# A change to a kernel

A Trainium2 kernel in raw Bass. Each change is traced through the code before it is run; then its result is given, and at the end why.

## The inputs

From the reference program:

~~~python
kernel_name = 'mk_conv_seq_d2_conv_nchw1024_r2_ce673d'
~~~

The reference program's inputs, by name, type and shape:

~~~text
x: float32 [32, 512, 14, 14]
L0_conv_w1: float32 [128, 512, 1, 1]
L0_conv_b1: float32 [128]
L0_conv_g1: float32 [128]
L0_conv_be1: float32 [128]
L0_conv_w2: float32 [128, 128, 3, 3]
L0_conv_b2: float32 [128]
L0_conv_g2: float32 [128]
L0_conv_be2: float32 [128]
L0_conv_w3: float32 [512, 128, 1, 1]
L0_conv_b3: float32 [512]
L0_conv_g3: float32 [512]
L0_conv_be3: float32 [512]
L0_conv_residual_scale: float32 [1]
L1_conv_w1: float32 [128, 512, 1, 1]
L1_conv_w2: float32 [128, 128, 3, 3]
L1_conv_w3: float32 [512, 128, 1, 1]
L1_conv_bias1b: float32 [1]
L1_conv_bias2a: float32 [1]
L1_conv_bias2b: float32 [1]
L1_conv_bias3a: float32 [1]
L1_conv_bias3b: float32 [1]
L1_conv_rscale: float32 [1]
L1_conv_rbias: float32 [1]
~~~

## The kernel

This version passes the check below. Parts that the changes do not touch are left out, as marked.

~~~python
from contextlib import ExitStack
import concourse.bass as bass
from concourse import mybir
F32 = mybir.dt.float32
F32R = mybir.dt.float32r
BF16 = mybir.dt.bfloat16
ALU = mybir.AluOpType
ACT = mybir.ActivationFunctionType
AXIS = mybir.AxisListType
P = 128
IMAGES, CHANNELS, H, W = 32, 512, 14, 14
CT = CHANNELS // P
QI = 4
Q = IMAGES // QI
U = 2 * Q
RW = QI * W
HALF = H // 2
N = HALF * RW
NQ = 2 * N
TAPS = 9
U3 = 12
WT = CT + TAPS + CT
BANK = 512
BANKS = 8
EPS = 1e-5
TINY = 1e-30
COUNT = float(IMAGES * H * W)
XQ = 4
XS = 4
CHUNKS = Q * NQ // P
BATCHES = -(-CHUNKS // 4)
B1, G1, BE1, B2, G2, BE2, B3, G3, BE3, NPAR = 0, 1, 2, 3, 4, 5, 6, 10, 14, 18
RES_SCALE, RSCALE, RBIAS, BIAS1B, BIAS2A, BIAS2B, BIAS3A, BIAS3B, NSC = 0, 1, 2, 3, 4, 5, 6, 7, 8
def build(nc, x_in, w0_in, w1_in, par_in, scal_in, out):
    with ExitStack() as ctx:
        at = -(-nc.sbuf_base // 32) * 32
        def region(size):
            nonlocal at
            start = at
            at += size
            return start
        XB = 4 * CT * N
        x_at = region(U * XB)
# ... lines 44 to 51 left out
        def place(name, shape, dtype, offset):
            return nc.alloc_sbuf_tensor_at(name, shape, dtype, offset=offset)
        x = place("x", [P, U, CT, N], F32, x_at)
        y = place("y", [P, Q, NQ], F32, y_at)
# ... lines 56 to 58 left out
        VB = 4 * 4 * N
        VK = ("vf", "vh")
        v0f, v0l, v0h = ([place(f"{n}0_{b}", [P, 4, N], d, work_at + (2 * b + k) * VB) for b in range(2)]
                         for n, d, k in (("vf", F32, 0), ("vl", F32R, 0), ("vh", F32R, 1)))
        PB = 4 * 2 * (HALF + 1) * RW
        a1p = [place(f"a1p_{b}", [P, 2, (HALF + 1) * RW], F32, work_at + 4 * VB + b * PB) for b in range(2)]
# ... lines 65 to 73 left out
        z = place("z", [P, CT * P], F32, work_at + 3 * 4 * 8 * P)
        xh = place("xh", [P, CT, NQ], F32R, work_at)
        xl = place("xl", [P, CT, NQ], F32R, work_at + 2 * XB)
        t1p = a1p[0]
        v_at = work_at + 4 * XB + PB
        v_places = (v_at, y_at)
        vf, vl, vh = ([place(f"{n}1_{b}", [P, 4, N], d, v_places[b] + k * VB) for b in range(2)]
                      for n, d, k in (("vf", F32, 0), ("vl", F32R, 0), ("vh", F32R, 1)))
        t2_at = v_at + 2 * VB
        t2f = place("t2f", [P, NQ], F32, t2_at)
        t2h = place("t2h", [P, NQ], F32R, t2_at + 4 * NQ)
        t2l = place("t2l", [P, NQ], F32R, t2_at + 8 * NQ)
        a2h = place("a2h", [P, NQ], F32R, t2_at + 12 * NQ)
        a2l = place("a2l", [P, NQ], F32R, t2_at + 16 * NQ)
        assert t2_at + 20 * NQ <= work_at + 56896 and raw3_at + 4 * (CT + 3) * P <= t2_at + 12 * NQ
        def halves(name, n, offset):
            return (place(name + "h", [P, n, P], F32R, offset), place(name + "l", [P, n, P], F32R, offset + 4 * n * P))
        wa0, wa1 = halves("wa0", CT, wa_at), halves("wa1", CT, wa_at)
        wu0, wu1 = halves("wu0", U3, wu_at), halves("wu1", U3, wu_at)
        wc, wd = halves("wc", CT, wc_at), halves("wd", CT, wd_at)
        us0 = place("us0", [P, 2, 3 * P], F32, wu_at + 4 * (U3 + 6) * P)
        def small(name, *shape, dtype=F32):
            nonlocal small_at
            n = 1
            for d in shape:
                n *= d
            t = place(name, [P, *shape], dtype, small_at)
            small_at += 32 * -(-4 * n // 32)
            return t
        par, scal = small("par", NPAR), small("scal", NSC)
        stats = small("stats", U, 6)
# ... lines 105 to 110 left out
        mean3, square3 = small("mean3", CT), small("square3", CT)
        asum, amean = small("asum", Q), small("amean", 1)
        half_g = small("half_g", 2 + CT)
        sp = small("sp", 8)
# ... lines 115 to 118 left out
        ps = ctx.enter_context(nc.psum_tensor("ps", [P, BANKS, BANK], F32))
        def sem(name):
            return ctx.enter_context(nc.semaphore(name))
# ... lines 122 to 140 left out
        sp_ready, sp_exp, sp_log = sem("sp_ready"), sem("sp_exp"), sem("sp_log")
        a2_act, a2_pool, pool_relu, asum_ready = (sem(n) for n in ("a2_act", "a2_pool", "pool_relu", "asum_ready"))
        turned, th_ready, tl_ready, moments_done = (sem(n) for n in ("turned", "th_ready", "tl_ready", "moments_done"))
        hh_ready, smat_ready, t_done, z_ready, q_done, m3_done = (
            sem(n) for n in ("hh_ready", "smat_ready", "t_done", "z_ready", "q_done", "m3_done"))
        a2h_ready, a2l_ready, a_done, s_ready, x1_ready = (
            sem(n) for n in ("a2h_ready", "a2l_ready", "a_done", "s_ready", "x1_ready"))
        xh_ready, xl_ready, b_done, t1_ready, v_ready = (
            sem(n) for n in ("xh_ready", "xl_ready", "b_done", "t1_ready", "v_ready"))
        vh_ready, vl_ready, m_done, ta_ready, tb_ready = (
            sem(n) for n in ("vh_ready", "vl_ready", "m_done", "ta_ready", "tb_ready"))
        t2_ready, t2h_ready, t2l_ready, d_done, sum_ready, y_ready = (
            sem(n) for n in ("t2_ready", "t2h_ready", "t2l_ready", "d_done", "sum_ready", "y_ready"))
        block = ctx.enter_context(nc.Block())
        def y_unit(u):
            return y[:, u // 2, (u % 2) * N:(u % 2 + 1) * N]
        def x_quad(q, c):
            return x[:, 2 * q:2 * q + 2, c, :]
        def flat(ap):
            return ap.rearrange("p a b -> p (a b)")
        def pair(ap):
            return ap.rearrange("p (k n) -> p k n", k=2)
        def padded(buf):
            return buf[:, :, :]
        def even_odd(buf):
            return buf[:, 0, 0:N], buf[:, 1, RW:RW + N]
        def into_padded(buf):
            start = flat(buf[:, :, :])
            step = (HALF + 1) * RW + RW
            return bass.AP(tensor=start.tensor, offset=start.offset, ap=[list(start.ap[0]), [step, 2], [1, N]])
        POOL_RELU = (2, 4, 6)
        ACT_RELU = tuple(q for q in range(Q) if q not in POOL_RELU)
        def quads_of(batch):
            return min((4 * batch + 4) * P - 1, CHUNKS * P - 1) // NQ + 1
        def chunks(batch):
            return range(4 * batch, min(4 * batch + 4, CHUNKS))
        def slot_a(q, c):
            return 2 * (c % 2) if q < 3 else 0
        def slot_d(q, c):
            return 2 * (c % 2) if q >= Q - 3 else 2
        @block.sync
        def _(sync):
            def load_x(u):
                sync.dma_start(x[:, u, :, :], x_in[:, u, :, :]).then_inc(x_loaded[u % XQ], 16)
# ... lines 185 to 191 left out
                sync.wait_ge(x0_loaded[c], 16)
            load_x(XQ)
            for u in range(XQ + 1, U):
                sync.wait_ge(x_loaded[u % XQ], 16 * ((u - 1) // XQ if u % XQ == 0 else u // XQ))
                load_x(u)
            sync.wait_ge(xl0_ready, U - 2)
            sync.wait_ge(conv1_done, U)
            sync.dma_start(raw3[:, :, :], w0_in[:, CT + TAPS:WT]).then_inc(w03_loaded, 16)
            sync.dma_start(raw1[:, :, :], w1_in).then_inc(w1_loaded, 16)
            for q in range(Q):
                if q < Q - 1:
                    sync.wait_ge(y_ready, 2 * q + 2)
                    sync.dma_start(out[:, 2 * q:2 * q + 2, :, :], x[:, 2 * q:2 * q + 2, :, :]).then_inc(out_stored, 16)
                else:
                    for c in range(CT):
                        sync.wait_ge(y_ready, 2 * q + c + 1)
                        sync.dma_start(out[:, 2 * q:2 * q + 2, c, :], x_quad(q, c)).then_inc(out_stored, 16)
            sync.wait_ge(out_stored, 16 * (Q - 1 + CT))
        @block.gpsimd
        def _(pool):
            steps = [0]
            def chain(instruction):
                steps[0] += 1
                instruction.then_inc(pool_done, 1)
                pool.wait_ge(pool_done, steps[0])
            def split_low(low, full, high):
                return nc.gpsimd.tensor_tensor(low, full, high.bitcast(F32), ALU.subtract)
            pool.wait_ge(conv1_done, U)
            chain(nc.gpsimd.memset(ident[:, :], 1.0))
            nc.gpsimd.affine_select(ident[:, :], ident[:, :], [[-1, P]], ALU.is_equal, 0.0, base=0, channel_multiplier=1).then_inc(ident_ready, 1)
            pool.wait_ge(bn_ready, 2)
            pool.wait_ge(y2_ready, Q)
            for q in POOL_RELU:
                nc.gpsimd.tensor_scalar(y[:, q, :], y[:, q, :], scale2[:, 0:1], shift2[:, 0:1], ALU.mult, ALU.add).then_inc(pool_relu, 1)
                pool.wait_ge(pool_relu, POOL_RELU.index(q) + 1)
                nc.gpsimd.tensor_scalar(y[:, q, :], y[:, q, :], 0.0, None, ALU.max).then_inc(a2_pool, 1)
            pool.wait_ge(wch_ready, 1)
            split_low(wc[1][:, :, :], raw3[:, :, :], wc[0][:, :, :]).then_inc(wcl_ready, 1)
            pool.wait_ge(wah_ready, 1)
            split_low(wa1[1][:, :, :], raw1[:, 0:CT, :], wa1[0][:, :, :]).then_inc(wb_ready, 1)
            g0, g1, g2 = (flat(raw1[:, CT + 3 * i:CT + 3 * i + 3, :]) for i in range(3))
            chain(nc.gpsimd.tensor_tensor(us1[:, 0], g0, g2, ALU.add))
            chain(nc.gpsimd.tensor_tensor(us1[:, 1], us1[:, 0], g1, ALU.subtract))
            chain(nc.gpsimd.tensor_tensor(us1[:, 0], us1[:, 0], g1, ALU.add))
            outer = raw1[:, CT:CT + TAPS, :].rearrange("p (a b) n -> p a b n", a=3)[:, 0:3:2]
            uh_outer = wu1[0][:, 0:6, :].rearrange("p (a b) n -> p a b n", a=2)
            ul_outer = wu1[1][:, 0:6, :].rearrange("p (a b) n -> p a b n", a=2)
            nc.gpsimd.tensor_copy(uh_outer, outer)
            chain(nc.gpsimd.tensor_copy(wu1[0][:, 6:12, :].rearrange("p b n -> p (b n)"), flat(us1[:, :, :])))
            nc.gpsimd.tensor_tensor(ul_outer, outer, uh_outer.bitcast(F32), ALU.subtract)
            nc.gpsimd.tensor_tensor(wu1[1][:, 6:12, :].rearrange("p b n -> p (b n)"), flat(us1[:, :, :]),
                                    wu1[0][:, 6:12, :].rearrange("p b n -> p (b n)").bitcast(F32), ALU.subtract).then_inc(wb_ready, 1)
            pool.wait_ge(wdh_ready, 1)
            split_low(wd[1][:, :, :], raw1[:, CT + TAPS:WT, :], wd[0][:, :, :]).then_inc(wb_ready, 1)
        @block.scalar
        def _(act):
            act.dma_start(par[:, :], par_in).then_inc(par_loaded, 16)
            act.dma_start(scal[:, :], scal_in.rearrange("(a n) -> a n", a=1).to_broadcast([P, NSC])).then_inc(par_loaded, 16)
            act.wait_ge(one_ready, 1)
            nc.scalar.activation(std[:, 0:1], one[:, 0:1], ACT.Sqrt)
            act.wait_ge(w0_loaded, 16)
            nc.scalar.activation(wa0[0][:, :, :], raw[:, 0:CT], ACT.Copy).then_inc(w1h_ready, 1)
            def split_high(u):
                act.wait_ge(x_loaded[u % XQ], 16 * (u // XQ if u % XQ == 0 else u // XQ + 1))
                if u >= XS:
                    act.wait_ge(conv1_done, u - XS + 1)
                nc.scalar.activation(xs0[u % XS][0][:, :, :], x[:, u, :, :], ACT.Copy).then_inc(xh0_ready, 1)
            def evacuate1(u):
                act.wait_ge(conv1_done, u + 1)
                nc.scalar.activation(y_unit(u), ps[:, u % XS, 0:N], ACT.Copy).then_inc(y1_ready, 1)
            for c in range(CT):
# ... lines 263 to 279 left out
            def square_root(n, w=1):
                act.wait_ge(var_ready, n)
                nc.scalar.activation(std[:, 0:w], var_eps[:, 0:w], ACT.Sqrt).then_inc(std_ready, 1)
# ... lines 283 to 286 left out
            def normalise1(q):
                if q >= 2:
                    act.wait_ge(v0_ready, 2 * (q - 1))
                nc.scalar.activation(into_padded(a1p[q % 2]), pair(y[:, q, :]), ACT.Relu,
                                     bias=shift1[:, 0:1], scale=scale1[:, 0:1]).then_inc(a1_ready, 1)
            def v0_high(q, k):
                act.wait_ge(v0_ready, 2 * q + k + 1)
                part = slice(2 * k, 2 * k + 2)
                nc.scalar.activation(v0h[q % 2][:, part, :], v0f[q % 2][:, part, :], ACT.Copy).then_inc(v0h_ready, 1)
            def evacuate2(q):
                act.wait_ge(conv2_done, 4 * q + 2)
                bank = 4 * (q % 2)
                nc.scalar.activation(y[:, q, N:NQ], ps[:, bank, 0:N], ACT.Copy, scale=-1.0)
                nc.scalar.activation(y[:, q, 0:N], ps[:, bank + 1, 0:N], ACT.Copy).then_inc(y2a_ready, 1)
            act.wait_ge(pad_ready, 2)
            normalise1(0)
# ... lines 303 to 305 left out
            for q in range(Q):
# ... lines 307 to 320 left out
                if q == 4:
                    act.wait_ge(w03_loaded, 16)
                    nc.scalar.activation(wc[0][:, :, :], raw3[:, :, :], ACT.Copy).then_inc(wch_ready, 1)
                if q == 5:
                    act.wait_ge(w1_loaded, 16)
                    nc.scalar.activation(wd[0][:, :, :], raw1[:, CT + TAPS:WT, :], ACT.Copy).then_inc(wdh_ready, 1)
                if q == 6:
                    nc.scalar.activation(wa1[0][:, :, :], raw1[:, 0:CT, :], ACT.Copy).then_inc(wah_ready, 1)
            square_root(2)
            act.wait_ge(bn_ready, 2)
            act.wait_ge(y2_ready, Q)
            def normalise2(q):
                nc.scalar.activation(y[:, q, :], y[:, q, :], ACT.Relu, bias=shift2[:, 0:1], scale=scale2[:, 0:1],
                                     accum_out=asum[:, q:q + 1]).then_inc(a2_act, 1)
            def turned_high(i):
                act.wait_ge(turned, i + 1)
                if i >= 3:
                    act.wait_ge(moments_done, i - 2)
                k = len(chunks(i))
                nc.scalar.activation(at3[i % 3][:, 0:k, 0:P], ps[:, i % 4, 0:k * P].rearrange("p (k n) -> p k n", k=k), ACT.Copy).then_inc(th_ready, 1)
# ... lines 341 to 350 left out
            def high_a2(q):
                if q in POOL_RELU:
                    act.wait_ge(a2_pool, POOL_RELU.index(q) + 1)
                else:
                    act.wait_ge(a2_act, ACT_RELU.index(q) + 1)
                if q > 0:
                    act.wait_ge(a_done, CT * q)
                nc.scalar.activation(a2h[:, :], y[:, q, :], ACT.Copy).then_inc(a2h_ready, 1)
            act.wait_ge(moments_done, BATCHES)
            nc.scalar.activation(hh[:, :], ps[:, 4, 0:P], ACT.Copy).then_inc(hh_ready, 1)
# ... lines 361 to 363 left out
            def relu1(q, c):
                act.wait_ge(s_ready, CT * q + c + 1)
                nc.scalar.activation(x_quad(q, c), x_quad(q, c), ACT.Relu, bias=shift3[:, c:c + 1]).then_inc(x1_ready, 1)
            def high_x(q, k):
                act.wait_ge(x1_ready, CT * q + 2 * k + 2)
                if q > 0:
                    act.wait_ge(b_done, q)
                part = slice(2 * k, 2 * k + 2)
                nc.scalar.activation(xh[:, part, :].rearrange("p c (u n) -> p c u n", u=2),
                                     x[:, 2 * q:2 * q + 2, part, :].rearrange("p u c n -> p c u n"), ACT.Copy).then_inc(xh_ready, 1)
            def fill_t1(q):
                act.wait_ge(b_done, q + 1)
                if q > 0:
                    act.wait_ge(v_ready, 2 * q)
                nc.scalar.activation(into_padded(t1p), ps[:, 0:2, 0:N], ACT.Identity, bias=bias_t1[:, 0:1]).then_inc(t1_ready, 1)
            def high_v(q, k):
                act.wait_ge(v_ready, 2 * q + k + 1)
                part = slice(2 * k, 2 * k + 2)
                nc.scalar.activation(vh[q % 2][:, part, :], vf[q % 2][:, part, :], ACT.Copy).then_inc(vh_ready, 1)
            def evacuate_m(q):
                act.wait_ge(m_done, 4 * q + 2)
                if q > 0:
                    act.wait_ge(t2l_ready, q)
                nc.scalar.activation(t2f[:, N:NQ], ps[:, 4, 0:N], ACT.Copy, scale=-1.0)
                nc.scalar.activation(t2f[:, 0:N], ps[:, 5, 0:N], ACT.Copy).then_inc(ta_ready, 1)
            def high_t2(q):
                act.wait_ge(t2_ready, q + 1)
                if q > 0:
                    act.wait_ge(d_done, CT * q)
                nc.scalar.activation(t2h[:, :], t2f[:, :], ACT.Identity, bias=bias_t2[:, 0:1]).then_inc(t2h_ready, 1)
            def finish(q, k):
                act.wait_ge(sum_ready, CT * q + CT)
                unit = x[:, 2 * q + k, :, :]
                nc.scalar.activation(unit, unit, ACT.Relu, bias=bias_y[:, 0:1]).then_inc(y_ready, 1)
            def finish_last(c):
                act.wait_ge(sum_ready, CT * (Q - 1) + c + 1)
                nc.scalar.activation(x_quad(Q - 1, c), x_quad(Q - 1, c), ACT.Relu, bias=bias_y[:, 0:1]).then_inc(y_ready, 1)
# ... lines 401 to 430 left out
        def _(dve):
            steps = [0]
            def chain(instruction):
                steps[0] += 1
                instruction.then_inc(dve_done, 1)
                dve.wait_ge(dve_done, steps[0])
# ... lines 437 to 440 left out
            def split_low(u):
                dve.wait_ge(xh0_ready, u)
                nc.vector.tensor_tensor(xs0[u % XS][1][:, :, :], x[:, u, :, :], xs0[u % XS][0][:, :, :].bitcast(F32),
                                        ALU.subtract).then_inc(xl0_ready, 1)
            def gather1(u):
                dve.wait_ge(y1_ready, u + 1)
                nc.vector.bn_stats(stats[:, u, :], y_unit(u)).then_inc(stats_done, 1)
# ... lines 448 to 450 left out
            dve.wait_ge(par_loaded, 32)
            for i, c in enumerate((G1, G2)):
                nc.vector.tensor_scalar(half_g[:, i:i + 1], par[:, c:c + 1], -0.5, None, ALU.mult).then_inc(half_ready, 1)
            for u in range(1, U - 1):
                split_low(u)
                if u >= 2:
                    gather1(u - 2)
                if u == 3:
                    dve.wait_ge(w0u_loaded, 16)
                    g0, g1, g2 = (flat(raw[:, CT + 3 * i:CT + 3 * i + 3, :]) for i in range(3))
                    nc.vector.tensor_tensor(us0[:, 0], g0, g2, ALU.add).then_inc(us0_ready, 1)
                    dve.wait_ge(us0_ready, 1)
                    nc.vector.tensor_tensor(us0[:, 1], us0[:, 0], g1, ALU.subtract).then_inc(us0_ready, 1)
                    dve.wait_ge(us0_ready, 2)
                    nc.vector.tensor_tensor(us0[:, 0], us0[:, 0], g1, ALU.add).then_inc(us0_ready, 1)
            for c in range(CT):
                dve.wait_ge(x15h_ready, c + 1)
# ... lines 468 to 473 left out
            def scale_shift(n, w, half_gamma, beta, scale, shift):
                dve.wait_ge(std_ready, n)
                chain(nc.vector.reciprocal(r0[:, 0:w], std[:, 0:w]))
                nc.vector.tensor_tensor(gr[:, 0:w], r0[:, 0:w], half_gamma, ALU.mult)
                chain(nc.vector.tensor_tensor(vrr[:, 0:w], r0[:, 0:w], var_eps[:, 0:w], ALU.mult))
                chain(nc.vector.tensor_tensor(vrr[:, 0:w], vrr[:, 0:w], r0[:, 0:w], ALU.mult))
                chain(nc.vector.scalar_tensor_tensor(scale, vrr[:, 0:w], -3.0, gr[:, 0:w], ALU.add, ALU.mult))
                dve.wait_ge(mean_ready, n)
                chain(nc.vector.tensor_tensor(r0[:, 0:w], mean_off[:, 0:w], scale, ALU.mult))
                nc.vector.tensor_tensor(shift, beta, r0[:, 0:w], ALU.subtract).then_inc(bn_ready, 1)
                dve.wait_ge(bn_ready, n)
            def batch_norm(n, bias, half_gamma, beta, scale, shift):
                chain(nc.vector.bn_aggr(mv[:, :], stats[:, :, :].rearrange("p g s -> p (g s)")))
                nc.vector.tensor_scalar(var_eps[:, 0:1], mv[:, 1:2], EPS, None, ALU.add).then_inc(var_ready, 1)
                nc.vector.scalar_tensor_tensor(mean_off[:, 0:1], mv[:, 0:1], bias, bias, ALU.add, ALU.subtract).then_inc(mean_ready, 1)
                scale_shift(n, 1, half_gamma, beta, scale, shift)
            def col(c, w=1):
                return par[:, c:c + w]
            dve.wait_ge(half_ready, 2)
            dve.wait_ge(stats_done, U)
# ... lines 494 to 497 left out
            def transform(sums, rows, k, done):
                if k == 0:
                    nc.vector.tensor_tensor(sums[:, 0:2, :], padded(rows)[:, :, 0:N], padded(rows)[:, :, RW:RW + N], ALU.subtract).then_inc(done, 1)
                else:
                    even, odd = even_odd(rows)
                    nc.vector.tensor_tensor(sums[:, 2, :], even, odd, ALU.add)
                    nc.vector.tensor_tensor(sums[:, 3, :], odd, even, ALU.subtract).then_inc(done, 1)
            def v0_sums(q):
                dve.wait_ge(a1_ready, q + 1)
                if q >= 2:
                    dve.wait_ge(conv2_done, 4 * (q - 1))
                transform(v0f[q % 2], a1p[q % 2], 0, v0_ready)
                transform(v0f[q % 2], a1p[q % 2], 1, v0_ready)
            def v0_low(q, k):
                dve.wait_ge(v0h_ready, 2 * q + k + 1)
                part = slice(2 * k, 2 * k + 2)
                nc.vector.tensor_tensor(v0l[q % 2][:, part, :], v0f[q % 2][:, part, :], v0h[q % 2][:, part, :].bitcast(F32),
                                        ALU.subtract).then_inc(v0l_ready, 1)
            def twice(ap):
                return ap.unsqueeze(1).broadcast_to([P, 2, N])
            def y2_sum(q):
                dve.wait_ge(conv2_done, 4 * q + 3)
                dve.wait_ge(y2a_ready, q + 1)
                nc.vector.scalar_tensor_tensor(pair(y[:, q, :]), twice(ps[:, 4 * (q % 2) + 2, 0:N]), 0.5, pair(y[:, q, :]),
                                               ALU.mult, ALU.add).then_inc(y2b_ready, 1)
            def y2_last(q):
                dve.wait_ge(conv2_done, 4 * q + 4)
                dve.wait_ge(y2b_ready, q + 1)
                m = ps[:, 4 * (q % 2) + 3, 0:N]
                nc.vector.scalar_tensor_tensor(y[:, q, 0:N], m, 0.5, y[:, q, 0:N], ALU.mult, ALU.add)
                nc.vector.scalar_tensor_tensor(y[:, q, N:NQ], m, -0.5, y[:, q, N:NQ], ALU.mult, ALU.add).then_inc(y2_ready, 1)
            def y2_stats(q):
                dve.wait_ge(y2_ready, q + 1)
                for u in (2 * q, 2 * q + 1):
                    nc.vector.bn_stats(stats[:, u, :], y_unit(u)).then_inc(stats_done, 1)
# ... lines 533 to 540 left out
            def sc(c):
                return scal[:, c:c + 1]
            nc.vector.scalar_tensor_tensor(sp[:, 0:1], s_, -1.0, s_, ALU.mult, ALU.max).then_inc(sp_ready, 1)
            for q in range(Q):
                if q > 0:
# ... lines 546 to 550 left out
                    y2_stats(q - 1)
                if q + 1 < Q:
                    v0_low(q + 1, 0)
                y2_sum(q)
                if q == 1:
                    dve.wait_ge(sp_exp, 1)
                    nc.vector.tensor_scalar(sp[:, 2:3], sp[:, 1:2], 1.0, None, ALU.add).then_inc(sp_ready, 1)
                    dve.wait_ge(sp_ready, 2)
                    chain(nc.vector.tensor_scalar(sp[:, 4:5], sp[:, 2:3], -1.0, TINY, ALU.add, ALU.add))
                    chain(nc.vector.reciprocal(sp[:, 5:6], sp[:, 4:5]))
                if q == 2:
                    dve.wait_ge(sp_log, 1)
                    chain(nc.vector.scalar_tensor_tensor(sp[:, 6:7], sp[:, 3:4], TINY, sp[:, 5:6], ALU.add, ALU.mult))
                    chain(nc.vector.tensor_tensor(sp[:, 4:5], sp[:, 6:7], sp[:, 1:2], ALU.mult))
                    chain(nc.vector.scalar_tensor_tensor(sp[:, 7:8], s_, 0.0, sp[:, 4:5], ALU.max, ALU.add))
                    nc.vector.tensor_scalar(g3s[:, :], par[:, G3:G3 + CT], sp[:, 7:8], None, ALU.mult)
                    chain(nc.vector.tensor_scalar(be3s[:, :], par[:, BE3:BE3 + CT], sp[:, 7:8], None, ALU.mult))
                    chain(nc.vector.tensor_scalar(half_g[:, 2:2 + CT], g3s[:, :], -0.5, None, ALU.mult))
                if q == 3:
                    nc.vector.tensor_tensor(bias_t1[:, :], sc(BIAS1B), sc(BIAS2A), ALU.add)
                    nc.vector.tensor_tensor(bias_t2[:, :], sc(BIAS2B), sc(BIAS3A), ALU.add)
                    chain(nc.vector.scalar_tensor_tensor(bias_y[:, :], sc(BIAS3B), sc(RSCALE), sc(RBIAS), ALU.mult, ALU.add))
            y2_last(Q - 1)
            y2_stats(Q - 1)
            dve.wait_ge(stats_done, 2 * U)
            batch_norm(2, col(B2), half_g[:, 1:2], col(BE2), scale2[:, :], shift2[:, :])
            def turned_low(i):
                dve.wait_ge(th_ready, i + 1)
                k = len(chunks(i))
                nc.vector.tensor_tensor(at3[i % 3][:, 0:k, P:2 * P], ps[:, i % 4, 0:k * P].rearrange("p (k n) -> p k n", k=k),
                                        at3[i % 3][:, 0:k, 0:P].bitcast(F32), ALU.subtract).then_inc(tl_ready, 1)
            for i in range(BATCHES):
                turned_low(i)
                for j, q in enumerate(POOL_RELU):
                    if i == 4 * j + 2:
                        dve.wait_ge(a2_pool, j + 1)
                        nc.vector.reduce_sum(asum[:, q:q + 1], y[:, q, :], AXIS.X).then_inc(asum_ready, 1)
            dve.wait_ge(a2_act, len(ACT_RELU))
            dve.wait_ge(asum_ready, len(POOL_RELU))
            chain(nc.vector.reduce_sum(amean[:, :], asum[:, :], AXIS.X))
            nc.vector.tensor_scalar(amean[:, :], amean[:, :], 1.0 / COUNT, None, ALU.mult).then_inc(asum_ready, 1)
            dve.wait_ge(hh_ready, 1)
            nc.vector.scalar_tensor_tensor(smat[:, :], ps[:, 4, P:2 * P], 2.0, hh[:, :], ALU.mult, ALU.add).then_inc(smat_ready, 1)
            def low_a2(q):
                dve.wait_ge(a2h_ready, q + 1)
                if q > 0:
                    dve.wait_ge(a_done, CT * q)
                nc.vector.tensor_tensor(a2l[:, :], y[:, q, :], a2h[:, :].bitcast(F32), ALU.subtract).then_inc(a2l_ready, 1)
            low_a2(0)
            dve.wait_ge(t_done, 1)
            nc.vector.tensor_tensor(z[:, :], ps[:, 5, :], flat(raw3[:, :, :]), ALU.mult).then_inc(z_ready, 1)
            dve.wait_ge(m3_done, 1)
            chain(nc.vector.tensor_copy(mean3[:, :], ps[:, 6, 0:CT]))
            nc.vector.tensor_tensor(square3[:, :], mean3[:, :], mean3[:, :], ALU.mult)
            chain(nc.vector.tensor_tensor(mean3[:, :], mean3[:, :], col(B3, CT), ALU.add))
            nc.vector.tensor_tensor(mean_off[:, :], mean3[:, :], col(B3, CT), ALU.subtract).then_inc(mean_ready, 1)
            dve.wait_ge(mean_ready, 3)
            dve.wait_ge(q_done, 1)
            chain(nc.vector.scalar_tensor_tensor(var_eps[:, :], ps[:, 7, 0:CT], 1.0 / COUNT, square3[:, :], ALU.mult, ALU.subtract))
            nc.vector.tensor_scalar(var_eps[:, :], var_eps[:, :], 0.0, EPS, ALU.max, ALU.add).then_inc(var_ready, 1)
            scale_shift(3, CT, half_g[:, 2:2 + CT], be3s[:, :], scale3[:, :], shift3[:, :])
            def sum1(q, c):
                dve.wait_ge(a_done, CT * q + c + 1)
                bank = slot_a(q, c)
                nc.vector.scalar_tensor_tensor(x_quad(q, c), ps[:, bank:bank + 2, 0:N], scale3[:, c:c + 1], x_quad(q, c),
                                               ALU.mult, ALU.add).then_inc(s_ready, 1)
            def low_x(q, c):
                dve.wait_ge(xh_ready, 2 * q + c // 2 + 1)
                nc.vector.tensor_tensor(pair(xl[:, c, :]), x_quad(q, c), pair(xh[:, c, :]).bitcast(F32), ALU.subtract).then_inc(xl_ready, 1)
            def v_sums(q, k):
                if k == 0:
                    dve.wait_ge(t1_ready, q + 1)
                    if q >= 2:
                        dve.wait_ge(m_done, 4 * (q - 1))
                    if q == 0:
                        dve.wait_ge(wb_ready, 3)
                transform(vf[q % 2], t1p, k, v_ready)
            def v_low(q, k):
                dve.wait_ge(vh_ready, 2 * q + k + 1)
                part = slice(2 * k, 2 * k + 2)
                nc.vector.tensor_tensor(vl[q % 2][:, part, :], vf[q % 2][:, part, :], vh[q % 2][:, part, :].bitcast(F32),
                                        ALU.subtract).then_inc(vl_ready, 1)
            def t2_sum(q):
                dve.wait_ge(m_done, 4 * q + 3)
                dve.wait_ge(ta_ready, q + 1)
                nc.vector.scalar_tensor_tensor(pair(t2f[:, :]), twice(ps[:, 6, 0:N]), 0.5, pair(t2f[:, :]), ALU.mult, ALU.add).then_inc(tb_ready, 1)
            def t2_last(q):
                dve.wait_ge(m_done, 4 * q + 4)
                dve.wait_ge(tb_ready, q + 1)
                nc.vector.scalar_tensor_tensor(t2f[:, 0:N], ps[:, 7, 0:N], 0.5, t2f[:, 0:N], ALU.mult, ALU.add)
                nc.vector.scalar_tensor_tensor(t2f[:, N:NQ], ps[:, 7, 0:N], -0.5, t2f[:, N:NQ], ALU.mult, ALU.add).then_inc(t2_ready, 1)
            def low_t2(q):
                dve.wait_ge(t2h_ready, q + 1)
                nc.vector.scalar_tensor_tensor(t2l[:, :], t2f[:, :], bias_t2[:, 0:1], t2h[:, :].bitcast(F32), ALU.add, ALU.subtract).then_inc(t2l_ready, 1)
            def sum2(q, c):
                dve.wait_ge(d_done, CT * q + c + 1)
                bank = slot_d(q, c)
                nc.vector.scalar_tensor_tensor(x_quad(q, c), ps[:, bank:bank + 2, 0:N], scal[:, RSCALE:RSCALE + 1], x_quad(q, c),
                                               ALU.mult, ALU.add).then_inc(sum_ready, 1)
            for t in range(-3, Q + 1):
                a, b, v, m, d = t + 3 < Q, 0 <= t + 2 < Q, 0 <= t + 1 < Q, 0 <= t < Q, 0 <= t - 1 < Q
# ... lines 652 to 684 left out
                    sum2(t - 1, 3)
                if b:
                    low_x(t + 2, 3)
                if t + 4 < Q:
                    low_a2(t + 4)
        @block.tensor
        def _(pe):
            def keep_warm(count, bank):
                for _ in range(count):
                    nc.tensor.matmul(ps[:, bank, 0:N], warm[:, 0:P], warm[:, :], start=True, stop=True)
            def three(bank, w, t, h, l, start, stop):
                for i, (a, v) in enumerate(((w[0], h), (w[0], l), (w[1], h))):
                    last = nc.tensor.matmul(ps[:, bank, 0:N], a[:, t, :], v, start=start and i == 0, stop=stop and i == 2)
                return last
            def by_tile(bank, split, ready):
                for c in range(CT):
                    pe.wait_ge(ready, c + 1)
                    h, l = split[0][:, c, :], split[1][:, c, :]
                    for i, (a, v) in enumerate(((wa0[0], h), (wa0[1], h), (wa0[0], l))):
                        last = nc.tensor.matmul(ps[:, bank, 0:N], a[:, c, :], v, start=c + i == 0, stop=c == CT - 1 and i == 2)
                return last
            pe.wait_ge(warm_ready, 1)
            keep_warm(10, BANKS - 1)
            pe.wait_ge(w1l_ready, 1)
            by_tile(0, xs0[0], x0l_ready).then_inc(conv1_done, 1)
            for u in range(1, U - 1):
                pe.wait_ge(xl0_ready, u)
                if u >= XS:
                    pe.wait_ge(y1_ready, u - XS + 1)
                for c in range(CT):
                    last = three(u % XS, wa0, c, xs0[u % XS][0][:, c, :], xs0[u % XS][1][:, c, :], c == 0, c == CT - 1)
                last.then_inc(conv1_done, 1)
            pe.wait_ge(y1_ready, U - XS)
            by_tile(XS - 1, xs0[XS - 1], x15l_ready).then_inc(conv1_done, 1)
            keep_warm(28, BANKS - 1)
            WINDOW = (1, 0, 2)
            def by_row(ap):
                return ap.rearrange("p (j w) -> p j w", w=RW)
            def window(bank, wu, k, dw, part, v, start, stop):
                a, b = max(1 - dw, 0) * QI, max(dw - 1, 0) * QI
                return nc.tensor.matmul(by_row(ps[:, bank, 0:N])[:, :, a:RW - b], wu[part][:, TILE[k] + dw, :], by_row(v[:, k, :])[:, :, b:RW - a],
                                        start=start, stop=stop)
            TILE = (3, 0, 6, 9)
            def product(bank, wu, k, h, l):
                for i, dw in enumerate(WINDOW):
                    for j, (part, v) in enumerate(((0, h), (0, l), (1, h))):
                        last = window(bank + k, wu, k, dw, part, v, i + j == 0, i + j == 4)
                return last
            pe.wait_ge(u0l_ready, 1)
            pe.wait_ge(v0h_ready, 1)
            for k in range(2):
                for dw in WINDOW:
                    for part in range(2):
                        window(k, wu0, k, dw, part, v0h[0], dw == 1 and part == 0, False)
            pe.wait_ge(v0l_ready, 1)
            for k in range(2):
                for dw in WINDOW:
                    last = window(k, wu0, k, dw, 0, v0l[0], False, dw == WINDOW[-1])
                last.then_inc(conv2_done, 1)
            pe.wait_ge(u0l_ready, 2)
            for q in range(Q):
                for k in range(0 if q > 0 else 2, 4):
                    pe.wait_ge(v0l_ready, 2 * q + k // 2 + 1)
                    if k == 0 and q > 1:
                        pe.wait_ge(y2_ready, q - 1)
                    product(4 * (q % 2), wu0, k, v0h[q % 2], v0l[q % 2]).then_inc(conv2_done, 1)
            pe.wait_ge(y2_ready, Q - 1)
            keep_warm(22, 0)
            def turn(i):
                last_quad = quads_of(i)
                pe.wait_ge(a2_act, sum(q < last_quad for q in ACT_RELU))
                if last_quad > POOL_RELU[0]:
                    pe.wait_ge(a2_pool, sum(q < last_quad for q in POOL_RELU))
                if i >= 4:
                    pe.wait_ge(tl_ready, i - 3)
                for k, j in enumerate(chunks(i)):
                    last = nc.tensor.transpose(ps[:, i % 4, k * P:(k + 1) * P], y[:, :, :].rearrange("p q n -> p (q n)")[:, j * P:(j + 1) * P], ident[:, :])
                last.then_inc(turned, 1)
            def moments(i):
                pe.wait_ge(tl_ready, i + 1)
                for k, j in enumerate(chunks(i)):
                    last = nc.tensor.matmul(ps[:, 4, 0:2 * P], at3[i % 3][:, k, 0:P], at3[i % 3][:, k, :], start=j == 0, stop=j == CHUNKS - 1)
                last.then_inc(moments_done, 1)
            pe.wait_ge(y2_ready, Q)
            pe.wait_ge(ident_ready, 1)
            for i in range(BATCHES):
                turn(i)
                if i >= 2:
                    moments(i - 2)
            moments(BATCHES - 2)
            moments(BATCHES - 1)
            def conv_a(q, c):
                bank = slot_a(q, c)
                for k in range(2):
                    part = slice(k * N, k * N + N)
                    last = three(bank + k, wc, c, a2h[:, part], a2l[:, part], True, True)
                last.then_inc(a_done, 1)
            def wait_a(q, c):
                if c == 0:
                    pe.wait_ge(a2l_ready, q + 1)
                if q < 3:
                    if CT * q + c - 1 > 0:
                        pe.wait_ge(s_ready, CT * q + c - 1)
                    if q == 2 and c == 0:
                        pe.wait_ge(t1_ready, 1)
                else:
                    pe.wait_ge(s_ready, CT * q + c)
                    if c == 0:
                        pe.wait_ge(t1_ready, q - 1)
            pe.wait_ge(asum_ready, len(POOL_RELU) + 1)
            for c in range(CT):
                last = nc.tensor.matmul(ps[:, 6, c:c + 1], raw3[:, c, :], amean[:, :], start=True, stop=True)
            last.then_inc(m3_done, 1)
            pe.wait_ge(smat_ready, 1)
            nc.tensor.matmul(ps[:, 5, :], smat[:, :], flat(raw3[:, :, :]), start=True, stop=True).then_inc(t_done, 1)
            pe.wait_ge(wcl_ready, 1)
            wait_a(0, 0)
            conv_a(0, 0)
            pe.wait_ge(z_ready, 1)
            for c in range(CT):
                last = nc.tensor.matmul(ps[:, 7, c:c + 1], z[:, c * P:(c + 1) * P], one[:, :], start=True, stop=True)
            last.then_inc(q_done, 1)
            conv_a(0, 1)
            keep_warm(6, 5)
            def conv_b(q):
                pe.wait_ge(wb_ready, 1)
                pe.wait_ge(s_ready, min(CT * (q + 2), CT * Q) if q > 0 else 2 * CT)
                for c in range(CT):
                    pe.wait_ge(xl_ready, CT * q + c + 1)
                    for k in range(2):
                        part = slice(k * N, k * N + N)
                        last = three(k, wa1, c, xh[:, c, part], xl[:, c, part], c == 0, c == CT - 1)
                last.then_inc(b_done, 1)
            def conv_m(q, k):
                if q == 0 and k == 0:
                    pe.wait_ge(wb_ready, 2)
                pe.wait_ge(vl_ready, 2 * q + k // 2 + 1)
                if q > 0:
                    if k < 2:
                        pe.wait_ge(ta_ready, q)
                    elif k == 2:
                        pe.wait_ge(tb_ready, q)
                    else:
                        pe.wait_ge(t2_ready, q)
                product(4, wu1, k, vh[q % 2], vl[q % 2]).then_inc(m_done, 1)
            def conv_d(q, c):
                if q == 0 and c == 0:
                    pe.wait_ge(wb_ready, 3)
                if c == 0:
                    pe.wait_ge(t2l_ready, q + 1)
                if q < Q - 3:
                    if q == 0 and c == 0:
                        pe.wait_ge(s_ready, CT * 3)
                    else:
                        pe.wait_ge(sum_ready, CT * q + c)
                elif q == Q - 3:
                    pe.wait_ge(sum_ready, CT * q + max(c - 1, 0))
                    if c == 0:
                        pe.wait_ge(t1_ready, Q)
                else:
                    pe.wait_ge(sum_ready, CT * q + c - 1)
                bank = slot_d(q, c)
                for k in range(2):
                    part = slice(k * N, k * N + N)
                    last = three(bank + k, wd, c, t2h[:, part], t2l[:, part], True, True)
                last.then_inc(d_done, 1)
            for t in range(-3, Q + 1):
                for c in range(CT):
                    if 0 <= t < Q:
                        conv_m(t, c)
                    if t + 3 < Q and not (t == -3 and c < 2):
                        wait_a(t + 3, c)
                        conv_a(t + 3, c)
                    if 0 <= t - 1 < Q:
                        conv_d(t - 1, c)
                if 0 <= t + 2 < Q:
                    conv_b(t + 2)
def kernel(x, L0_conv_w1, L0_conv_b1, L0_conv_g1, L0_conv_be1, L0_conv_w2, L0_conv_b2, L0_conv_g2, L0_conv_be2,
           L0_conv_w3, L0_conv_b3, L0_conv_g3, L0_conv_be3, L0_conv_residual_scale, L1_conv_w1, L1_conv_w2,
           L1_conv_w3, L1_conv_bias1b, L1_conv_bias2a, L1_conv_bias2b, L1_conv_bias3a, L1_conv_bias3b,
           L1_conv_rscale, L1_conv_rbias):
    import numpy as np
    import concourse.bacc as bacc
    from concourse.bass_utils import run_bass_kernel_spmd
    def weights(w1, w2, w3):
        a = np.asarray(w1).reshape(P, CT, P).transpose(2, 1, 0)
        b = np.asarray(w2).reshape(P, P, TAPS).transpose(1, 2, 0)
        c = np.asarray(w3).reshape(CT, P, P).transpose(2, 0, 1)
        return np.ascontiguousarray(np.concatenate([a, b, c], axis=1))
    def columns(*vectors):
        return np.ascontiguousarray(np.concatenate([np.asarray(v).reshape(-1, P).T for v in vectors], axis=1))
    arrays = {
        "x_dram": np.ascontiguousarray(np.asarray(x).reshape(Q, QI, CT, P, HALF, 2, W).transpose(3, 0, 5, 2, 4, 6, 1)).reshape(P, U, CT, N),
        "w0_dram": weights(L0_conv_w1, L0_conv_w2, L0_conv_w3),
        "w1_dram": weights(L1_conv_w1, L1_conv_w2, L1_conv_w3),
        "par_dram": columns(L0_conv_b1, L0_conv_g1, L0_conv_be1, L0_conv_b2, L0_conv_g2, L0_conv_be2,
                            L0_conv_b3, L0_conv_g3, L0_conv_be3),
        "scal_dram": np.concatenate([np.asarray(v) for v in (
            L0_conv_residual_scale, L1_conv_rscale, L1_conv_rbias, L1_conv_bias1b, L1_conv_bias2a,
            L1_conv_bias2b, L1_conv_bias3a, L1_conv_bias3b)]),
    }
    nc = bacc.Bacc("TRN2", target_bir_lowering=False, num_devices=1)
    args = [nc.dram_tensor(n, a.shape, mybir.dt.from_np(a.dtype), kind="ExternalInput").ap() for n, a in arrays.items()]
    out = nc.dram_tensor("out_dram", (P, U, CT, N), F32, kind="ExternalOutput").ap()
    build(nc, *args, out)
    r = run_bass_kernel_spmd(nc, [arrays], core_ids=[0])
    y = r.results[0]["out_dram"].reshape(P, Q, 2, CT, HALF, W, QI).transpose(1, 6, 3, 0, 4, 2, 5)
    return np.ascontiguousarray(y).reshape(IMAGES, CHANNELS, H, W)
~~~

## The check

Each version is built for the chip and then run in the instruction-level simulator with its race detector on. The run must end, and the outputs must be finite and agree with the reference within bounds. A version can fail by a data race, a semaphore race, a deadlock, NaN or inf, wrong values, a read of memory that it has not written, or a refusal by the build. The simulator fills memory that was never written with NaN and refuses most reads of bytes that still belong to an earlier tile.

## Change 1, to the kernel above

~~~diff
--- before.py
+++ after.py
@@ -224,7 +224,6 @@
             for q in POOL_RELU:
                 nc.gpsimd.tensor_scalar(y[:, q, :], y[:, q, :], scale2[:, 0:1], shift2[:, 0:1], ALU.mult, ALU.add).then_inc(pool_relu, 1)
                 pool.wait_ge(pool_relu, POOL_RELU.index(q) + 1)
-                nc.gpsimd.tensor_scalar(y[:, q, :], y[:, q, :], 0.0, None, ALU.max).then_inc(a2_pool, 1)
             pool.wait_ge(wch_ready, 1)
             split_low(wc[1][:, :, :], raw3[:, :, :], wc[0][:, :, :]).then_inc(wcl_ready, 1)
             pool.wait_ge(wah_ready, 1)
@@ -583,8 +582,8 @@
                 turned_low(i)
                 for j, q in enumerate(POOL_RELU):
                     if i == 4 * j + 2:
-                        dve.wait_ge(a2_pool, j + 1)
-                        nc.vector.reduce_sum(asum[:, q:q + 1], y[:, q, :], AXIS.X).then_inc(asum_ready, 1)
+                        dve.wait_ge(pool_relu, j + 1)
+                        nc.vector.tensor_scalar(y[:, q, :], y[:, q, :], 0.0, 0.0, ALU.max, ALU.add, asum[:, q:q + 1]).then_inc(a2_pool, 1)
             dve.wait_ge(a2_act, len(ACT_RELU))
             dve.wait_ge(asum_ready, len(POOL_RELU))
             chain(nc.vector.reduce_sum(amean[:, :], asum[:, :], AXIS.X))
~~~

### Trace

1. The diff, hunk by hunk.
- Hunk 1 (GpSimd): removes `tensor_scalar(y[:, q, :], y[:, q, :], 0.0, None, ALU.max).then_inc(a2_pool, 1)` for q = 2, 4, 6. It touches `y` and `a2_pool`; the waits on `pool_relu` stay.
- Hunk 2 (VectorE, loop over `BATCHES`): the wait on `a2_pool` becomes `wait_ge(pool_relu, j + 1)`. The `reduce_sum` with `then_inc(asum_ready, 1)` becomes an in-place max on `y[:, q, :]` with accumulator `asum[:, q:q + 1]` and `then_inc(a2_pool, 1)`. It touches `y`, `asum`, `pool_relu`, `a2_pool`, `asum_ready`.

2. Numbers. RW = 56, HALF = 7, N = 392, NQ = 784, Q = 8. CHUNKS = 8·784/128 = 49 and BATCHES = 13. `quads_of(i)` = min(512(i+1) − 1, 6271) // 784 + 1:
- i = 0: 511 → 1; i = 1: 1023 → 2; i = 2: 1535 → 2; i = 3: 2047 → 3
- i = 5: 3071 → 4; i = 6: 3583 → 5
- i = 8: 4607 → 6; i = 9: 5119 → 7; i = 10: 5631 → 8; i = 12: 6271 → 8

3. `a2_pool`, waits on TensorE. `turn(i)` waits for `sum(q < last_quad for q in POOL_RELU)` once `last_quad > 2`. That is 1 from i = 3, 2 from i = 6 and 3 from i = 9. The increments now come from VectorE after `turned_low(i)` at `i == 4 * j + 2`, so at i = 2, 6 and 10.

4. Can increment 1 arrive before `turn(3)` needs it? It follows `turned_low(2)`, which waits `th_ready >= 3`. That comes from `turned_high(2)`, which waits `turned >= 3`, given by `turn(2)`. With `quads_of(2)` = 2, `turn(2)` has no wait on `a2_pool`. GpSimd gives `pool_relu` 1 after `bn_ready >= 2` and `y2_ready >= Q`, both incremented by VectorE ahead of this loop. The first increment is reachable, and `turn(3)` proceeds.

5. `turn(4)` and `turn(5)` need `a2_pool >= 1` and `tl_ready >= 1`, `>= 2`. VectorE supplies these from `turned_low(0)` and `turned_low(1)`, so both can run.

6. Can increment 2 arrive before `turn(6)` needs it?
- `turn(6)` covers columns 3072 to 3583 of the flattened `y`. Quad 4 starts at 3136, so `last_quad` = 5 and TensorE stands at `pe.wait_ge(a2_pool, 2)`.
- Increment 2 is the new instruction for j = 1, q = 4, placed on the VectorE queue after `turned_low(6)`.
- `turned_low(6)` opens with `dve.wait_ge(th_ready, 7)`.
- `th_ready` reaches 7 in `turned_high(6)`, which opens with `act.wait_ge(turned, 7)`.
- `turned` reaches 7 only on the last transpose of `turn(6)`, behind the wait on `a2_pool`.

The lines that call `turned_high` are left out. The printed body gives one increment per call, each behind `turned >= i + 1`. TensorE waits on VectorE, VectorE on ScalarE and ScalarE on TensorE. The only other producer of `a2_pool` was the GpSimd line removed by hunk 1. In the passing code that producer depended on no transpose, so no such cycle existed. The values at the stall are `a2_pool` = 1, `turned` = 6 and `th_ready` at most 6, on every schedule.

7. The last trip has the same shape. `turn(9)` needs `a2_pool >= 3`, which is given after `turned_low(10)`, and that needs `turned >= 11`. This second cycle lies behind the first.

8. `asum_ready`. The three increments from `reduce_sum` are gone. After the loop VectorE still runs `dve.wait_ge(asum_ready, len(POOL_RELU))`, a wait for 3. The only printed increment left is on the `amean` scaling, which comes after that wait on the same queue. TensorE's `pe.wait_ge(asum_ready, len(POOL_RELU) + 1)` asks for 4. The passing count was 3 + 1 = 4, which matches the printed lines exactly; the new total is at most 1. This wait could never be met either.

9. Does the new instruction race with GpSimd on `y[:, q, :]`? GpSimd's scale and shift carries `then_inc(pool_relu, 1)` in the order q = 2, 4, 6, with `pool.wait_ge(pool_relu, ...)` between them. Value j + 1 therefore means quad `POOL_RELU[j]` is written, and `dve.wait_ge(pool_relu, j + 1)` closes the read.

10. Does TensorE read quad 2 while VectorE rewrites it? Quad 2 starts at column 1568. `turn(2)` ends at 1535, and `turn(3)` stands behind `a2_pool >= 1`, attached to the rewriting instruction. The one execution before the stall is ordered against its readers.

11. Operands. `y` and `asum` are fp32 in SBUF, and both scalars are immediates. The Trainium skill, "VectorE: DVE Perf Modes", treats an op that also writes its accumulator as a main instruction plus an accumulator read, so the form exists on this engine. How the builder takes the seventh positional argument, and whether `asum` then holds the sum, the Trainium skill does not say. No memory or PSUM bank is added.

12. Weighing. The cycle of step 6 is certain on every schedule and is met first, at batch 6 of the transposes. The cycle at batch 9 and the unmet `asum_ready` waits follow it. The accesses that run before it are ordered by steps 9 and 10. A refusal of the new call at build time cannot be excluded, but no printed line points to it. The run is expected to stop in a deadlock with TensorE waiting for `a2_pool >= 2`.

Verdict before the run: it deadlocks (chance of passing: 1 in 100).

### Result

The version deadlocked.

~~~text
DeadlockException: Deadlock detected!
simulate(): machine quiescent with 14 timeline(s) still parked — deadlock:
  Core 0: PE waits for DVE, DVE waits for ACT, ACT waits for PE.
  Core 0: PE is stuck at I-2156 (EventSemaphore, just before kernel.py:760): a2_pool (Sem156) is 1 and must be >= 2. DVE I-1069 (TensorScalarPtr, kernel.py:586) would add 1, but comes 1 instruction after I-1067, where DVE is stuck; 1 more instruction would add to it.
  Core 0: DVE is stuck at I-1067 (TensorTensor, kernel.py:579): th_ready (Sem160) is 6 and must be >= 7. ACT I-436 
~~~

## Trying a fix

Steps 6, 7 and 8 found it. PE's `a2_pool` 1 of 2 and DVE's `th_ready` 6 of 7 are step 6's stall; the third line is cut. The second and third maxima must follow `turned_low(5)` and `turned_low(8)`, and both `asum_ready` waits need counts that still exist.

~~~diff
--- before.py
+++ after.py
@@ -582,9 +582,9 @@
                 turned_low(i)
                 for j, q in enumerate(POOL_RELU):
-                    if i == 4 * j + 2:
+                    if i == 3 * j + 2:
                         dve.wait_ge(pool_relu, j + 1)
                         nc.vector.tensor_scalar(y[:, q, :], y[:, q, :], 0.0, 0.0, ALU.max, ALU.add, asum[:, q:q + 1]).then_inc(a2_pool, 1)
             dve.wait_ge(a2_act, len(ACT_RELU))
-            dve.wait_ge(asum_ready, len(POOL_RELU))
+            dve.wait_ge(a2_pool, len(POOL_RELU))
             chain(nc.vector.reduce_sum(amean[:, :], asum[:, :], AXIS.X))
             nc.vector.tensor_scalar(amean[:, :], amean[:, :], 1.0 / COUNT, None, ALU.mult).then_inc(asum_ready, 1)
@@ -791,5 +791,5 @@
                     if c == 0:
                         pe.wait_ge(t1_ready, q - 1)
-            pe.wait_ge(asum_ready, len(POOL_RELU) + 1)
+            pe.wait_ge(asum_ready, 1)
             for c in range(CT):
                 last = nc.tensor.matmul(ps[:, 6, c:c + 1], raw3[:, c, :], amean[:, :], start=True, stop=True)
~~~

The maxima now follow batches 2, 5 and 8, just ahead of `turn(3)`, `turn(6)` and `turn(9)`, which need them. `a2_pool >= 3` covers the three accumulator writes, and the one remaining `asum_ready` increment marks `amean`. The new risks are the accumulator's value, unread before the stall, and a left-out wait on `asum_ready`. Neither looks likely, so a pass is expected. Chance of passing: 88 in 100.

The patched version passed the check.

The pass confirms that every wait is met and that the fused maximum and sum give outputs within bounds; the patched version was not run on a chip. The patch cures the fault and keeps the change. It gives up slack: VectorE reaches the second and third waits on `pool_relu` at batches 5 and 8, not 6 and 10. The word "must" ahead of the patch is too strict: by the printed waits, `turned_low(5)` and `turned_low(8)` are only the latest places for the second and third maxima. The second could also follow batch 3 or 4 (not run). No run tested a hunk alone.

## Why change 1 failed

The fault is a cycle of semaphore waits. The rule comes from the code: a wait is never met if an increment that it needs is queued behind an instruction that depends on work after that wait.

`pe.wait_ge(a2_pool, ...)` also stands in the kernel before the change. There GpSimd supplied the count without waiting on any transpose.

A chip would hang too (not run): the Trainium skill, "Debugging Trainium Hangs", names unsatisfiable semaphore waits as a cause of hangs.

The trace in hindsight. Step 6 decided it; it holds, and so do steps 7 and 8. Step 6 rested on the left-out calls of `turned_high`; the message confirms that ScalarE waits for TensorE. The value `turned` = 6 is not printed.

The failing run settles the doubt of steps 11 and 12 about a refusal: the new `tensor_scalar` was built. Step 11's other doubt, whether `asum` holds the sum, is met by the patched version, whose outputs agree within the bounds of the check. The batch 9 cycle (step 7) and the unmet `asum_ready` waits (step 8) were never reached in the failing run; the patched version has neither.

To carry over. When an increment moves to another engine's queue, list the waits ahead of it there and check, trip by trip, whether any depends on the instruction that waits for the increment. When an instruction is replaced, recount the semaphore it used to increment against every wait on it.
